# A change to a kernel

A Trainium2 kernel in raw Bass. Each change is traced through the code before it is run; then its result is given, and at the end why.

## The inputs

The reference program's inputs, by name, type and shape:

~~~text
x: float32 [12500, 48]
src: int32 [200000]
dst: int32 [200000]
edge_attr_32: float32 [200000, 32]
edge_attr_48: float32 [200000, 48]
L0_gnn_W1: float32 [128, 128]
L0_gnn_b1: float32 [128]
L0_gnn_W2: float32 [128, 48]
L0_gnn_b2: float32 [48]
L1_gnn_eps: float32 [1]
~~~

## The kernel

This version passes the check below. Parts that the changes do not touch are left out, as marked.

~~~python
import math
from contextlib import ExitStack
import concourse.bass as bass
from concourse import mybir
F32 = mybir.dt.float32
F32R = mybir.dt.float32r
I32 = mybir.dt.int32
U32 = mybir.dt.uint32
ALU = mybir.AluOpType
ACT = mybir.ActivationFunctionType
AX = mybir.AxisListType
N = 12500
D = 48
DE = 32
H = 128
E = 200000
P = 128
TILES = 4
GE = P * TILES
UNROLL = 4
WIN = 48
GROUPS = -(-E // GE)
ITERS = -(-GROUPS // UNROLL)
LAST = GROUPS - 1 - (ITERS - 1) * UNROLL
SLOTS = ITERS * UNROLL
EPAD = SLOTS * GE
HALVES = SLOTS // 2
CHUNKS = 10
CN = N // CHUNKS
CB = 10
NP = CN // CB
PAIRS = SLOTS // 2
PARTS = 2
RING = 8
TALL = P // 2
SUMS = 2 * D + 1
MSGW = 100
HB = CB // 2
PIECES = 2 * CHUNKS
EARLY = CHUNKS - 1
NORM_ITER = ITERS - 1 - 2 * EARLY
ACCW = P * ITERS
XROWS = N + 1
TROWS = -(-(XROWS + P) // P) * P
NORM_EPS = 1e-5
PLACED = 3
BANKS = 4
SPLIT_X = 8
FIRST_PICK, LAST_PICK = SPLIT_X + PIECES // 4 + 1, 2 * ITERS - 3
SPLIT_X1 = LAST_PICK
LAST_HALVES = ((EARLY - 1, 1), (EARLY, 1))
ROUND = 1.5 * 2 ** 23
FIRST = 4
LISTED, SPLITS = 3, 4
SRC_AT = PIECES * HB * D - SLOTS * TILES
def plan(rates, last_group):
    picks, units, done, begun = [], {}, 0, None
    for s, rate in rates:
        units[s] = []
        for n in range(math.ceil(done), math.ceil(done + rate)):
            at, end = s + (n - done) / rate, s + (n + 1 - done) / rate
            if n % CHUNKS == 0:
                begun = at
            units[s].append((n // CHUNKS, n % CHUNKS))
            if n % CHUNKS == CHUNKS - 1:
                select = math.ceil(end - 0.38)
                picks.append((select + 1, math.floor(begun - 1.9), select))
        done += rate
    kept = [p for p in picks if p[0] <= last_group]
    return kept, {s: [(q, c) for q, c in u if q < len(kept)] for s, u in units.items()}
def thirds_of(products):
    n = len(products)
    return [n * k // 3 - 1 for k in (1, 2, 3)] if n >= 3 else []
def plan_pairs(first, last):
    picks, units = [], {}
    for s in range(first, last, 4):
        for begin, end in ((s, s), (s + 1, s + 1), (s + 2, s + 3)):
            if end >= last:
                continue
            q, each = len(picks), CHUNKS // (end - begin + 1)
            for step in range(begin, end + 1):
                units[step] = [(q, (step - begin) * each + c) for c in range(each)]
            picks.append((2 * (end + 2) + 1, begin - 1, end + 1))
    return picks, units
AHEAD = 2
PLAN0, PRODUCTS0 = plan_pairs(FIRST_PICK, LAST_PICK)
PICK0_OF = {group: q for q, (group, _, _) in enumerate(PLAN0)}
PLAN, PRODUCTS = plan([(s, 10 if s < 0 else 8 if s < UNROLL * NORM_ITER else 7) for s in range(-AHEAD, GROUPS)], GROUPS - 1)
PICK_OF = {group: q for q, (group, _, _) in enumerate(PLAN)}
THIRDS0 = {u[k] for u in PRODUCTS0.values() for k in thirds_of(u)}
THIRDS = {u[k] for s, u in PRODUCTS.items() if s >= 0 for k in thirds_of(u)}
assert len(PICK_OF) == len(PLAN) and UNROLL * LISTED <= SLOTS and SLOTS % SPLITS == 0
assert CHUNKS * NP * CB == N and NP <= P and ACCW >= N and ITERS <= P and CB * D <= GE and WIN + D + DE == P
assert TROWS // P * D <= ACCW and UNROLL * GE <= SRC_AT
assert all(HB * D * (i - NORM_ITER + 1) <= SRC_AT + UNROLL * TILES * i for i in range(NORM_ITER, ITERS))
def build(nc, x, xT, src_tiles, dst_tiles, dst_groups, e32, e48, w1, w2, b1, b2, eps, ident, iota, center, normed,
          src_rows, src_columns, places, earlier, spare, out):
    ctx = ExitStack()
    with ctx:
        def sb(name, shape, dt=F32):
            return ctx.enter_context(nc.sbuf_tensor(name, shape, dt))
        def pb(name, shape, dt=F32):
            return ctx.enter_context(nc.psum_tensor(name, shape, dt))
        def sem(name):
            return ctx.enter_context(nc.semaphore(name))
        def sems(name, n):
            return [sem(f"{name}{k}") for k in range(n)]
        rows_dram = nc.dram_tensor("rows_dram", (SLOTS, P), F32, kind="Internal").ap()
        x1_dram = nc.dram_tensor("x1_dram", (N, D), F32, kind="Internal").ap()
        table = [nc.dram_tensor(f"table{n}_dram", (TROWS, D), F32, kind="Internal").ap() for n in range(2)]
        ident_sb = sb("ident_sb", [P, P])
        iota_sb = sb("iota_sb", [P, WIN])
        center0 = sb("center0", [SUMS, D])
        center1 = sb("center1", [SUMS, D])
        b2_mean = sb("b2_mean", [P, 1])
        w2_sb = sb("w2_sb", [H, D])
        b1_sb = sb("b1_sb", [H, 1])
        b2_sb = sb("b2_sb", [P, D])
        res_scale = sb("res_scale", [P, 1])
        norm_eps = sb("norm_eps", [P, 1])
        root_eps = sb("root_eps", [P, 1])
        zeros = sb("zeros", [P, 1])
        ones = sb("ones", [ITERS, P])
        low = sb("low", [ITERS, UNROLL])
        high = sb("high", [ITERS, UNROLL])
        base = sb("base", [ITERS, UNROLL])
        wide = sb("wide", [ITERS, UNROLL])
        normed_sb = sb("normed_sb", [ITERS, 1])
        late = sb("late", [ITERS, UNROLL])
        base_row = sb("base_row", [1, SLOTS], I32)
        n_wide = sb("n_wide", [1, 1])
        n_wide_i = sb("n_wide_i", [1, 1], I32)
        rel = sb("rel", [P, SLOTS, TILES])
        dst_t = rel[:, :, :].rearrange("p g t -> p (g t)").bitcast(I32)
        idx = sb("idx", [P, 2, TILES], U32)
        edge = sb("edge", [P, RING, TILES, P])
        hot = sb("hot", [P, UNROLL, TILES, WIN], F32R)
        x_win = sb("x_win", [P, UNROLL, TALL])
        w_edge = sb("w_edge", [P, UNROLL, H])
        edgeT = sb("edgeT", [P, UNROLL, GE])
        hT = sb("hT", [H, 2, GE])
        by_slot = edgeT[:, :, :].rearrange("p u e -> p (u e)")
        e48_sb = by_slot[:, GE:GE + UNROLL * TILES * D].rearrange("p (u t f) -> p u t f", u=UNROLL, t=TILES)
        pre1 = by_slot[:, GE + UNROLL * TILES * D:GE + 2 * UNROLL * TILES * D].rearrange("p (u t f) -> p u t f", u=UNROLL, t=TILES)
        msg = sb("msg", [P, UNROLL, TILES, MSGW], F32R)
        places_sb = sb("places_sb", [NP, CHUNKS])
        at_place = sb("at_place", [NP, PLACED, CHUNKS, P], F32R)
        place_row = sb("place_row", [NP, PLACED, P])
        col_place = sb("col_place", [P, SLOTS])
        spread = col_place[0:ITERS, :].rearrange("p (q c) -> p q c", c=UNROLL)
        col_rest = sb("col_rest", [P, SLOTS])
        picked = sb("picked", [P, D, CB])
        x1_parts = sb("x1_parts", [NP, CHUNKS, PARTS, CB * D], F32R)
        acc = sb("acc", [P, ACCW])
        zero_table = acc[:, 0:TROWS // P * D]
        staged_sb = sb("staged_sb", [P, CN])
        staged = staged_sb[0:SUMS, :]
        feats = sb("feats", [NP, PIECES, HB * D])
        resid_sb = sb("resid_sb", [P, PIECES * HB * D])
        resid = resid_sb[0:NP, :].rearrange("p (c n) -> p c n", c=PIECES)
        dst_g = resid_sb[0:ITERS, 0:UNROLL * GE].bitcast(I32)
        rows_sb = resid_sb[0:SLOTS // SPLITS, 0:SPLITS * P]
        src_all = resid_sb[:, SRC_AT:SRC_AT + SLOTS * TILES].bitcast(U32)
        square = sb("square", [NP, 2, HB * D])
        mean = sb("mean", [NP, PIECES, HB])
        var = sb("var", [NP, PIECES, HB])
        std = sb("std", [NP, PIECES, HB])
        rstd = sb("rstd", [NP, PIECES, HB])
        dst_idx = sb("dst_idx", [P, TILES], U32)
        dst_f = staged_sb[:, 2 * P:2 * P + TILES]
        w_full = sb("w_full", [P, H])
        earlier_sb = staged_sb[:, 0:P]
        spare_sb = sb("spare_sb", [P, 1])
        same = picked[:, :, :].rearrange("p f k -> p (f k)")[:, 0:P]
        same_earlier = picked[:, :, :].rearrange("p f k -> p (f k)")[:, P:2 * P]
        n_earlier = staged_sb[:, P + D:P + D + 1]
        to_spare = staged_sb[:, P + D + 1:P + D + 2]
        target = sb("target", [P, 1], U32)
        addend = staged_sb[:, P:P + D]
        ps_t = [pb(f"ps_t{k}", [P, GE]) for k in range(2)]
        ps_h = [pb(f"ps_h{k}", [H, GE]) for k in range(2)]
        ps_as = pb("ps_as", [P, H + 2 * WIN])
        ps_a = [ps_as[0:WIN, 0:H], ps_as[TALL:TALL + WIN, 0:H]]
        ps_s = [ps_as[0:SUMS, H + k * WIN:H + (k + 1) * WIN] for k in range(2)]
        ps_out = pb("ps_out", [P, 2 * TILES * D + CHUNKS])
        ps_m = ps_out[:, 0:2 * TILES * D].rearrange("p (g t f) -> p g t f", g=2, t=TILES)
        ps_iota = ps_out[:, 0:WIN]
        ps_places = ps_out[0:NP, 2 * TILES * D:]
        ps_nodes = pb("ps_nodes", [P, GE])
        ps_early = pb("ps_early", [P, CB * D])[:, :]
        ps_picked = [ps[:, 0:CB * D] for ps in (*ps_h, *ps_t)]
        ps_rows = ps_nodes[0:SLOTS // SPLITS, 0:SPLITS * P]
        ps_row, ps_merged = ps_t[1][:, 0:P], ps_h[1][:, 0:D]
        s_dst_g = sem("s_dst_g")
        s_dst_t = sem("s_dst_t")
        s_ident = sem("s_ident")
        s_normed = sem("s_normed")
        s_const = sem("s_const")
        s_set = sem("s_set")
        s_table = sem("s_table")
        s_spread = sem("s_spread")
        s_wide = sem("s_wide")
        s_windows = sem("s_windows")
        s_n_wide = sem("s_n_wide")
        s_known = sem("s_known")
        s_prologue = sem("s_prologue")
        s_general = sem("s_general")
        s_passed = sem("s_passed")
        s_xT = sem("s_xT")
        s_x = sem("s_x")
        s_x1 = sem("s_x1")
        s_out = sem("s_out")
        s_iota = sem("s_iota")
        s_first_src = sem("s_first_src")
        s_src = sem("s_src")
        s_listed = sem("s_listed")
        s_rows_x = sem("s_rows_x")
        s_turned = sem("s_turned")
        s_rows = sem("s_rows")
        s_rows_dram = sem("s_rows_dram")
        s_rel = sem("s_rel")
        s_dst_again = sem("s_dst_again")
        N_CONST = 17
        def layer_sems(n):
            per_slot = {"edges": 2 if n else RING // 2, "rows": RING, "row": PLACED, **({} if n else {"window": UNROLL})}
            counts = ("onehot", "awin", "stat", "trans", "edgeT", "pre", "h", "msgp", "sum", "high", "msg", "seg", "acc",
                      "parts", "zeroed", "places", "third", "ten", "picked", "staged", "nodes",
                      "resid", "square", "var", "std", "rstd", "norm")
            return {**{w: sems(f"s{n}_{w}", k) for w, k in per_slot.items()}, **{w: sem(f"s{n}_{w}") for w in counts}}
        def general_sems(n):
            counts = ("zeroed", "table", "idx", "edges", "dst", "rows", "trans", "edgeT", "pre", "h", "msgp", "sum",
                      "msg", "row", "same", "merged", "addend", "added", "step")
            return {w: sem(f"g{n}_{w}") for w in counts}
        S0, S1 = layer_sems(0), layer_sems(1)
        G0, G1 = general_sems(0), general_sems(1)
        block = ctx.enter_context(nc.Block())
        def wait_group(eng, s, i, u, back=0):
            if UNROLL * i + u - back < 0:
                return
            eng.wait_ge(s, i * UNROLL + (u - back + 1))
        def wait_count(eng, s, h, per, n):
            if isinstance(h, int) and per * h + n <= 0:
                return
            eng.wait_ge(s, h * per + n)
        def peeled(eng, body, count):
            body(0)
            with eng.Fori(1, count) as i:
                body(i)
        def chunk_of(i):
            late = i - NORM_ITER
            return divmod(late, 2) if 0 <= late < 2 * EARLY else None
        def layer(body, tail):
            for g in range(GROUPS + tail):
                i, u = divmod(g, UNROLL)
                body(i, u, chunk_of(i), chunk_of(i - 1))
        def layer_by_pairs(body):
            for p in range(HALVES + 3):
                body(p)
        def pair(p):
            return [g for g in (2 * p, 2 * p + 1) if p >= 0 and g < GROUPS]
        def wait_for(eng, s, g):
            if g >= 0:
                eng.wait_ge(s, g + 1)
        def piece_at(p, back):
            if p - back == 2 * ITERS - 5:
                return EARLY - 1, 1
            late = (p - back) // 2 - NORM_ITER
            return divmod(late, 2) if (p - back) % 2 == 0 and 0 <= late < 2 * EARLY - 1 else None
        def is_group(i, u):
            return 0 <= i * UNROLL + u < GROUPS
        def number(piece, after=0):
            return piece[0] * 2 + (piece[1] + after)
        def gathered(S, g):
            return TILES - 1 if g in (PICK_OF if S is S1 else PICK0_OF) else TILES
        def landed(S, g):
            return 16 * sum(gathered(S, k) for k in range(g % RING, g + 1, RING))
        def turns(q):
            return q // PLACED + 1
        def groups_of(i):
            return range(LAST + 1 if last_iteration(i) else UNROLL)
        def first_iteration(i):
            return isinstance(i, int) and i == 0
        def last_iteration(i):
            return isinstance(i, int) and i == ITERS - 1
        def first_nodes(eng, held, name, i):
            fresh = [eng.alloc_register(f"{name}{i}_{u}") for u in range(UNROLL)]
            eng.load(fresh, base_row[0:1, i * UNROLL:(i + 1) * UNROLL])
            values = [eng.snap(r, donate=True).with_bounds(min_val=0, max_val=N - WIN) for r in fresh]
            for r in held:
                eng.free_register(r)
            held[:] = fresh
            return values
        def by_width(eng, general, windowed):
            eng.wait_ge(s_known, 2)
            wide_groups = eng.value_load(n_wide_i[0:1, 0:1], min_val=0, max_val=SLOTS)
            with eng.If(wide_groups > 0):
                general()
            with eng.Else():
                windowed()
        def one(t, piece):
            return t[:, bass.ds(number(piece), 1)]
        def nodes_in_psum(piece):
            bank = ps_early if piece in LAST_HALVES else ps_nodes
            return bank[0:NP, 0:HB * D].unsqueeze(1)
        def chunks_of(nodes):
            return nodes.rearrange("p (c h) n -> p c (h n)", h=2)
        def by_chunk(sums):
            return sums[:, 0:N].rearrange("d (c n) -> d c n", c=CHUNKS)
        def by_node(dram):
            return dram.rearrange("(c p k) f -> p c (k f)", c=CHUNKS, p=NP)
        def store_chunk(sp, n, c):
            S, dram, nodes, done = ((S0, x1_dram, feats, s_x1), (S1, out, resid, s_out))[n]
            sp.wait_ge(S["norm"], number((c, 1), 1))
            sp.dma_start(by_node(dram)[:, bass.ds(c, 1)], chunks_of(nodes)[:, bass.ds(c, 1)]).then_inc(done, 16)
        @block.sync
        def _(sp):
            def load_e32(done, half, slot):
                sp.dma_start(edge[:, slot:slot + 2, :, 2 * D:P].rearrange("p g t f -> p (g t) f"),
                             e32[bass.ds(half, 1), :, :].rearrange("a p (t f) -> (a p) t f", f=DE)).then_inc(done, 16)
            def load_e48(done, half, slot):
                sp.dma_start(e48_sb[:, slot:slot + 2, :, :].rearrange("p g t f -> p (g t f)"),
                             e48[bass.ds(half, 1), :, :].rearrange("a p n -> (a p) n")).then_inc(done, 16)
# ... lines 323 to 327 left out
            def load_row(S, q, group):
                if q >= PLACED:
                    sp.wait_ge(S["places"], q - PLACED + 1)
                sp.dma_start(place_row[:, q % PLACED, :], rows_dram[group:group + 1, :].to_broadcast([NP, P])).then_inc(S["row"][q % PLACED], 16)
            def load_rows(steps):
                for q, (group, find, _) in enumerate(PLAN):
                    if find in steps:
                        load_row(S1, q, group)
            starts = []
            def loads0(p):
# ... lines 338 to 356 left out
                stored = i - NORM_ITER - 6
                if p % 2 == 1 and stored >= 0 and stored % 2 == 0:
                    store_chunk(sp, 0, stored // 2)
            def loads1(i, c):
# ... lines 361 to 367 left out
                if first_iteration(i):
                    for k in range((ITERS - 1 - NORM_ITER - 6) // 2 + 1, CHUNKS):
                        store_chunk(sp, 0, k)
                    load_rows(range(-1, 2))
                if c is not None:
                    store_chunk(sp, 1, c)
            def loads_and_stores():
                for i in range(1, ITERS):
                    stored = i - NORM_ITER - 3
                    loads1(i, stored // 2 if stored >= 0 and stored % 2 == 0 else None)
            def windowed():
                for p in range(3):
# ... lines 380 to 395 left out
            def general_layer(G, n):
                def loads(h):
                    wait_count(sp, G["added"], h, 32 * TILES, 0)
                    sp.dma_start(idx[:, 0:2, :].rearrange("p g t -> p (g t)"),
                                 src_tiles[:, bass.ds(h * 2 * TILES, 2 * TILES)]).then_inc(G["idx"], 16)
                    (load_e48 if n else load_e32)(G["edges"], h, 0)
                sp.wait_ge(G["zeroed"], 1)
                sp.dma_start(table[n].rearrange("(p r) f -> p (r f)", p=P), zero_table).then_inc(G["table"], 16)
                peeled(sp, loads, HALVES)
                sp.wait_ge(G["added"], 16 * TILES * SLOTS)
                sp.wait_ge(G["table"], 16)
                sp.dma_start(chunks_of(resid), by_node(table[n][0:N, :])).then_inc(G["table"], 16)
# ... lines 408 to 423 left out
        def _(pool):
            def gather(cols, rows_of, index, done):
                pool.indirect_dma_start(out=cols, out_offset=None, in_=rows_of,
                                        in_offset=bass.IndirectOffsetOnAxis(ap=index, axis=0)).then_inc(done, 16)
            def src_of(i, u, t):
                return src_all[:, (i * UNROLL + u) * TILES + t:(i * UNROLL + u) * TILES + t + 1]
            def thirds_before(products, step):
                return sum(len(thirds_of(u)) for s, u in products.items() if 0 <= s < step)
            def in_step(g, k):
                p = g // 2 - 2
                if k == 0:
                    wait_for(pool, S0["awin"], p)
                elif k == 1:
                    wait_for(pool, S0["msgp"], 2 * p - 4)
                elif k < 4:
                    wait_for(pool, S0["pre"], 2 * p - 4 + k)
                elif k < 7 and p >= 0 and thirds_of(PRODUCTS0.get(p, ())):
                    pool.wait_ge(S0["third"], thirds_before(PRODUCTS0, p) + k - 3)
            def in_thirds(g, t):
                step = g - 4
                if step >= 0 and t < 3 and thirds_of(PRODUCTS.get(step, ())):
                    pool.wait_ge(S1["third"], thirds_before(PRODUCTS, step) + t + 1)
            def gathers(S, rows_of, read, i):
                for u in groups_of(i):
                    g = i * UNROLL + u
                    if S is S1:
                        wait_for(pool, S[read], g - RING)
                    for t in range(gathered(S, g)):
                        if S is S0:
                            in_step(g, g % 2 * TILES + t)
                        else:
                            in_thirds(g, t)
                        gather(edge[:, g % RING, t, D:2 * D], rows_of, src_of(i, u, t), S["rows"][g % RING])
            pool.wait_ge(s_first_src, 16)
            gathers(S0, x, "trans", 0)
            def windowed():
                def others(S, rows_of, read):
                    for i in range(1, ITERS):
                        if S is S0 and i == FIRST:
                            pool.wait_ge(s_src, 16)
                        gathers(S, rows_of, read, i)
                others(S0, x, "trans")
                pool.wait_ge(s_x1, 16 * CHUNKS)
                gathers(S1, x1_dram, "sum", 0)
                others(S1, x1_dram, "sum")
# ... lines 469 to 486 left out
            def general():
                for u in range(UNROLL):
                    pool.wait_ge(S0["rows"][u], 16 * TILES)
                general_layer(G0, 0)
                pool.wait_ge(s_x1, 16 * CHUNKS)
                general_layer(G1, 1)
            by_width(pool, general, windowed)
        @block.scalar
        def _(act):
# ... lines 496 to 505 left out
            def squares(S, slot, centred):
                nc.scalar.activation(square[:, slot:slot + 1, :], centred, ACT.Square).then_inc(S["square"], 1)
            def deviations(S, c):
                act.wait_ge(S["var"], number(c, 1))
                nc.scalar.activation(one(std, c), one(var, c), ACT.Sqrt, bias=norm_eps[0:NP, :], scale=1.0 / D).then_inc(S["std"], 1)
            def squares_of_sums(n, S, c):
                act.wait_ge(S["resid" if n else "nodes"], number(c, 1))
                squares(S, c[1], one(resid, c) if n else nodes_in_psum(c))
            def stage(S, i, c):
                act.wait_ge(S["acc"], i * UNROLL)
                nc.scalar.activation(staged[:, :].unsqueeze(1), by_chunk(acc[0:SUMS, :])[:, bass.ds(c, 1), :], ACT.Copy).then_inc(S["staged"], 1)
            def steps0(p):
# ... lines 518 to 520 left out
                for g in pair(p - 2):
                    wait_for(act, S0["msgp"], pair(p - 2)[-1])
                    nc.scalar.activation(msg[:, g % UNROLL, :, 0:D], ps_m[:, g % 2, :, :], ACT.Copy).then_inc(S0["high"], 1)
                if piece_at(p, 5) is not None:
                    deviations(S0, piece_at(p, 5))
                for g in pair(p - 1):
# ... lines 527 to 530 left out
                c = piece_at(p, 3)
                if c is not None and c[1] == 0:
                    stage(S0, (p - 3) // 2, c[0])
                if piece_at(p, 4) is not None:
                    squares_of_sums(0, S0, piece_at(p, 4))
                if p == 2 * LISTED + 3:
                    act.wait_ge(s_turned, 1)
                    nc.scalar.activation(rows_sb, ps_rows, ACT.Copy).then_inc(s_rows, 1)
            def steps1(i, u, c, before):
                if before is not None and u == 1:
                    squares_of_sums(1, S1, before)
                if is_group(i, u):
                    wait_group(act, S1["sum"], i, u)
                    nc.scalar.activation(msg[:, u, :, 0:D], pre1[:, u, :, :], ACT.Relu).then_inc(S1["high"], 1)
                if c is not None and c[1] == 0 and u == 2:
                    stage(S1, i, c[0])
                if before is not None and u == 2:
                    deviations(S1, before)
            def windowed():
                for n, S in ((0, S0), (1, S1)):
                    if n == 0:
                        layer_by_pairs(steps0)
                        act.wait_ge(S0["msg"], GROUPS)
                        nc.scalar.activation(ps_iota, iota_sb[:, :], ACT.Copy).then_inc(s_iota, 1)
                    else:
                        layer(steps1, 0)
                    for h in range(2):
                        squares_of_sums(n, S, (EARLY, h))
                    for h in range(2):
                        deviations(S, (EARLY, h))
            def norm(S):
                for m in range(PIECES + 1):
                    if m < PIECES:
                        if m >= 2:
                            act.wait_ge(S["var"], m - 1)
                        act.wait_ge(S["resid"], m + 1)
                        squares(S, m % 2, one(resid, divmod(m, 2)))
                    if m >= 1:
                        deviations(S, divmod(m - 1, 2))
            def general_steps0(h):
                for u in range(2):
                    wait_count(act, G0["trans"], h, 2, u + 1)
                    nc.scalar.activation(edgeT[:, 0, :], ps_t[0][:, :], ACT.Copy).then_inc(G0["edgeT"], 1)
                    wait_count(act, G0["pre"], h, 2, u + 1)
                    nc.scalar.activation(hT[:, 0, :], ps_h[0][:, :], ACT.Relu, bias=b1_sb[:, :]).then_inc(G0["h"], 1)
            def general_steps1(h):
                for u in range(2):
                    wait_count(act, G1["sum"], h, 2, u + 1)
                    nc.scalar.activation(pre1[:, 1, :, :], pre1[:, 0, :, :], ACT.Relu).then_inc(G1["msg"], 1)
            def general():
                peeled(act, general_steps0, HALVES)
                norm(S0)
                peeled(act, general_steps1, HALVES)
                norm(S1)
# ... lines 585 to 589 left out
        def _(pe):
# ... lines 591 to 598 left out
            def sum_messages(S, g):
                if S is S1 and g % 2 == 0:
                    wait_for(pe, S["acc"], g - 1)
                wait_for(pe, S["msg"], g)
                for t in range(TILES):
                    last = nc.tensor.matmul(ps_s[g % 2], lhsT=msg[:, g % UNROLL, t, 0:SUMS], rhs=hot[:, g % UNROLL, t, :],
                                            start=(t == 0), stop=(t == TILES - 1))
                last.then_inc(S["seg"], 1)
            def output_layer(g):
                wait_for(pe, S0["h"], g)
                for t in range(TILES):
                    last = nc.tensor.matmul(ps_m[:, g % 2, t, :], lhsT=hT[:, g % 2, t * P:(t + 1) * P], rhs=w2_sb[:, :],
                                            start=True, stop=True)
                last.then_inc(S0["msgp"], 1)
            def turn_places():
                n = SLOTS // SPLITS
                pe.wait_ge(s_listed, 1)
                for k in range(SPLITS):
                    last = nc.tensor.transpose(ps_rows[:, k * P:(k + 1) * P], col_place[:, k * n:(k + 1) * n], ident_sb[:, :])
                last.then_inc(s_turned, 1)
            def transposes(g):
                pe.wait_ge(S0["rows"][g % RING], landed(S0, g))
                for t in range(TILES):
                    if t == 1:
                        pe.wait_ge(S0["window"][g % UNROLL], 16 * (g // UNROLL) + 16)
                    last = nc.tensor.transpose(ps_t[g % 2][:, t * P:(t + 1) * P], edge[:, g % RING, t, :], ident_sb[:, :])
                last.then_inc(S0["trans"], 1)
            def edges_there(p):
                pe.wait_ge(S0["edges"][p % (RING // 2)], 16 * (p // (RING // 2)) + 16)
            def steps0(p):
# ... lines 629 to 644 left out
                for g in pair(p - 2):
                    output_layer(g)
                if p >= 2 and pair(p + 1):
                    edges_there(p + 1)
                for g in pair(p - 1):
# ... lines 650 to 663 left out
                c = piece_at(p, 4)
                if c is not None:
                    pe.wait_ge(S0["staged"], c[0] + 1)
                    if c == (EARLY - 1, 1):
# ... lines 668 to 671 left out
            def steps1(i, u, c, before):
                if u % 2 == 0:
                    for back in (2, 1):
                        if is_group(i, u - back):
                            sum_messages(S1, i * UNROLL + u - back)
                if before is not None and u == 0:
                    pe.wait_ge(S1["staged"], before[0] + 1)
                    to_nodes(S1, staged, before)
                pick_rows(S1, PRODUCTS.get(i * UNROLL + u, ()), ps_picked)
            def pick_rows(S, products, banks):
                for q, c in products:
                    if c == 0:
                        if S is S0 and q > 0:
                            pe.wait_ge(S["picked"], 2 * q - 1)
                        pe.wait_ge(S["places"], q + 1)
                    for part in range(PARTS):
                        if part:
                            if (q, c) in (THIRDS0 if S is S0 else THIRDS):
                                last.then_inc(S["third"], 1)
                        last = nc.tensor.matmul(banks[q % len(banks)], lhsT=at_place[:, q % PLACED, c, :], rhs=x1_parts[:, c, part, :],
                                                start=(c == 0 and part == 0), stop=(c == CHUNKS - 1 and part == PARTS - 1))
                    if c == CHUNKS - 1:
                        last.then_inc(S["ten"], 1)
            def to_nodes(S, sums, c):
                for k in range(HB):
                    first = c[1] * HB + k
                    last = nc.tensor.matmul(nodes_in_psum(c)[:, 0, k * D:(k + 1) * D], lhsT=sums[:, first:first + (NP - 1) * CB + 1:CB],
                                            rhs=(center0 if S is S0 else center1)[:, :], start=True, stop=True)
                last.then_inc(S["nodes"], 1)
            def last_to_nodes(S):
                pe.wait_ge(S["acc"], GROUPS)
                for h in range(2):
                    pe.wait_ge(S["resid" if S is S1 else "norm"], 2 * EARLY - 1 + h)
                    to_nodes(S, acc[0:SUMS, EARLY * CN:N], (EARLY, h))
            def windowed():
                layer_by_pairs(steps0)
                last_to_nodes(S0)
                pe.wait_ge(S0["parts"], 2 * PARTS * PIECES)
                for step in range(-AHEAD, 0):
                    pick_rows(S1, PRODUCTS[step], ps_picked)
                layer(steps1, 2)
                last_to_nodes(S1)
            def merge_tiles(G, h, u):
                for t in range(TILES):
                    n = u * TILES + t
                    wait_count(pe, G["dst"], h, 2, u + 1)
                    wait_count(pe, G["same"], h, 2 * TILES, n)
                    nc.tensor.transpose(ps_row, dst_f[:, t:t + 1].to_broadcast([P, P]), ident_sb[:, :]).then_inc(G["row"], 1)
                    wait_count(pe, G["addend"], h, 2 * TILES, n)
                    wait_count(pe, G["msg"], h, 2, u + 1)
                    wait_count(pe, G["same"], h, 2 * TILES, n + 1)
                    nc.tensor.matmul(ps_merged, lhsT=same[:, :], rhs=pre1[:, 1, t, :], start=True, stop=True).then_inc(G["merged"], 1)
            def general_steps0(h):
                for u in range(2):
                    pe.wait_ge(G0["edges"], h * 16 + 16)
                    wait_count(pe, G0["rows"], h, 64 * TILES, (u + 1) * 32 * TILES)
                    for t in range(TILES):
                        last = nc.tensor.transpose(ps_t[0][:, t * P:(t + 1) * P], edge[:, u, t, :], ident_sb[:, :])
                    last.then_inc(G0["trans"], 1)
                    wait_count(pe, G0["edgeT"], h, 2, u + 1)
                    nc.tensor.matmul(ps_h[0][:, :], lhsT=w_full[:, :], rhs=edgeT[:, 0, :], start=True, stop=True).then_inc(G0["pre"], 1)
                    wait_count(pe, G0["h"], h, 2, u + 1)
                    for t in range(TILES):
                        last = nc.tensor.matmul(ps_m[:, 0, t, :], lhsT=hT[:, 0, t * P:(t + 1) * P], rhs=w2_sb[:, :], start=True, stop=True)
                    last.then_inc(G0["msgp"], 1)
                    merge_tiles(G0, h, u)
            def general_steps1(h):
                for u in range(2):
                    merge_tiles(G1, h, u)
            def general():
                pe.wait_ge(s_known, 2)
                peeled(pe, general_steps0, HALVES)
                peeled(pe, general_steps1, HALVES)
            by_width(pe, general, windowed)
        @block.vector
        def _(dve):
            def linked(s):
                count = [0]
                def link(ins):
                    count[0] += 1
                    ins.then_inc(s, 1)
                    dve.wait_ge(s, count[0])
                return link
            link = linked(s_prologue)
            nc.vector.memset(zeros[:, :], 0.0)
            nc.vector.memset(norm_eps[:, :], NORM_EPS)
            nc.vector.memset(x_win[:, :, :], 0.0)
            nc.vector.memset(center1[2 * D:SUMS, :], 0.0)
            link(nc.vector.memset(ones[:, :], 1.0))
            dve.sem_inc(s_set, 1)
            nc.vector.tensor_scalar(msg[:, :, :, 2 * D:SUMS].rearrange("p g t o -> p (g t o)"), norm_eps[:, :].to_broadcast([P, UNROLL * TILES]),
                                    0.0, 1.0, ALU.mult, ALU.add)
            dve.wait_ge(s_dst_g, 16)
            by_group = dst_g.rearrange("p (g e) -> p g e", g=UNROLL)
            link(nc.vector.tensor_reduce(low[:, :], by_group, AX.X, ALU.min))
            link(nc.vector.tensor_scalar(base[:, :], low[:, :], float(N - WIN), None, ALU.min))
            dve.wait_ge(s_ident, 16)
            nc.vector.tensor_tensor(spread[:, :, :], ident_sb[0:ITERS, 0:ITERS].unsqueeze(2).to_broadcast([ITERS, ITERS, UNROLL]),
                                    base[:, :].unsqueeze(1).to_broadcast([ITERS, ITERS, UNROLL]), ALU.mult).then_inc(s_spread, 1)
            dve.wait_ge(s_normed, 16)
            nc.vector.tensor_scalar(late[:, :], base[:, :], normed_sb[:, :], None, ALU.is_lt)
            link(nc.vector.tensor_reduce(high[:, :], by_group, AX.X, ALU.max))
            link(nc.vector.tensor_tensor(high[:, :], high[:, :], base[:, :], ALU.subtract))
            nc.vector.scalar_tensor_tensor(wide[:, :], high[:, :], float(WIN), late[:, :], ALU.is_ge, ALU.max).then_inc(s_wide, 1)
            dve.wait_ge(s_windows, 1)
            nc.vector.tensor_copy(base_row[:, :], ps_t[0][0:1, 0:SLOTS]).then_inc(s_known, 1)
            dve.wait_ge(s_n_wide, 1)
            link(nc.vector.tensor_reduce(n_wide[:, :], ps_t[1][0:1, 0:UNROLL], AX.X, ALU.add))
            nc.vector.tensor_copy(n_wide_i[:, :], n_wide[:, :]).then_inc(s_known, 1)
            dve.wait_ge(s_dst_t, 16)
            link(nc.vector.tensor_tensor(rel[:, :, :], dst_t.rearrange("p (g t) -> p g t", t=TILES),
                                         ps_t[0][:, 0:SLOTS].unsqueeze(2).to_broadcast([P, SLOTS, TILES]), ALU.subtract))
            dve.wait_ge(s_const, 16 * N_CONST)
            link(nc.vector.tensor_copy(ps_places, places_sb[:, :]))
            link(nc.vector.tensor_reduce(b2_mean[:, :], b2_sb[:, :], AX.X, ALU.add))
            link(nc.vector.tensor_scalar(b2_mean[:, :], b2_mean[:, :], 1.0 / D, None, ALU.mult))
            link(nc.vector.tensor_tensor(center0[2 * D:SUMS, :], b2_sb[2 * D:SUMS, :], b2_mean[2 * D:SUMS, :].to_broadcast([1, D]), ALU.subtract))
            link(nc.vector.tensor_scalar(res_scale[:, :], res_scale[:, :], 2.0, None, ALU.add))
            def list_places(step):
                places = col_place[:, 0:SLOTS]
                src_col = src_all.rearrange("p (g t) -> p g t", t=TILES)[:, :, TILES - 1]
                if step == 0:
                    dve.wait_ge(s_first_src, 16)
                    dve.wait_ge(s_src, 16)
                    link(nc.vector.tensor_scalar(places, src_col, 1.0 / CB, 0.5 / CB - 0.5, ALU.mult, ALU.add))
                elif step == 1:
                    link(nc.vector.tensor_scalar(places, places, ROUND, None, ALU.add))
                elif step == 2:
                    link(nc.vector.tensor_scalar(col_rest[:, :], places, -ROUND, -float(CB), ALU.add, ALU.mult))
                else:
                    nc.vector.tensor_tensor(col_rest[:, :], col_rest[:, :], src_col, ALU.add).then_inc(s_listed, 1)
            def onehots(g, rows, numbers):
                return nc.vector.tensor_tensor(rows, numbers.unsqueeze(1).to_broadcast([P, TILES, WIN]),
                                               rel[:, g:g + 1, :].rearrange("p g t -> p (g t)").unsqueeze(2)
                                               .to_broadcast([P, TILES, WIN]), ALU.is_equal)
            starts, held = [], []
            def accumulate(S, g):
                if g % UNROLL == 0:
                    starts[:] = first_nodes(dve, held, S["acc"].name, g // UNROLL)
                first = starts[g % UNROLL]
                if S is S1 or g % 2 == 1:
                    wait_for(dve, S["acc"], g - 1)
                if S is S1 and g % 2 == 0:
                    wait_for(dve, S["seg"], min(g + 1, GROUPS - 1))
                nc.vector.tensor_tensor(acc[0:SUMS, bass.ds(first, WIN)], acc[0:SUMS, bass.ds(first, WIN)], ps_s[g % 2], ALU.add).then_inc(S["acc"], 1)
            def low_part(S, g):
                slot = g % UNROLL
                high = msg[:, slot, :, 0:D].bitcast(F32)
                if S is S0:
                    nc.vector.tensor_tensor(msg[:, slot, :, D:2 * D], ps_m[:, g % 2, :, :], high, ALU.subtract).then_inc(S["msg"], 1)
                else:
                    nc.vector.scalar_tensor_tensor(msg[:, slot, :, D:2 * D], pre1[:, slot, :, :], 0.0, high, ALU.max, ALU.subtract).then_inc(S["msg"], 1)
            def offset_messages(p):
                if pair(p):
                    wait_for(dve, S0["high"], pair(p)[-1])
                for q, (_, find, _) in enumerate(PLAN0):
                    if find == p + 2:
                        find_places(S0, q)
                for g in pair(p):
                    low_part(S0, g)
            def place_windows(p):
                if not pair(p - 3):
                    wait_for(dve, S0["awin"], p)
                for g in pair(p):
                    nc.vector.tensor_copy(w_edge[0:WIN, g % UNROLL, :], ps_a[g % 2]).then_inc(S0["stat"], 1)
            def zero_sums(read, c, pieces=1):
                dve.wait_ge(read, c * pieces + pieces)
                nc.vector.tensor_copy(by_chunk(acc[0:SUMS, :])[:, bass.ds(c, 1), :], zeros[0:SUMS, :].unsqueeze(1).to_broadcast([SUMS, 1, CN])).then_inc(S0["zeroed"], 1)
            def steps0(p):
                for q, (_, _, select) in enumerate(PLAN0):
                    if select == p:
                        select_rows(S0, PLAN0, q, [ps_early])
                if p == 3:
                    dve.wait_ge(s_xT, 16 * CHUNKS)
                if pair(p - 3):
                    wait_for(dve, S0["seg"], pair(p - 3)[-1])
                if pair(p):
                    place_windows(p)
                for g in pair(p - 3):
                    accumulate(S0, g)
                if 2 * LISTED <= p < 2 * LISTED + 2:
                    for step in range(2):
                        list_places(2 * (p - 2 * LISTED) + step)
                for g in pair(p + 1):
                    onehots(g, edge[:, g % RING, :, 0:WIN], iota_sb[:, :]).then_inc(S0["onehot"], 1)
                if p == 0:
                    nc.vector.memset(acc[0:SUMS, 0:N], 0.0).then_inc(s_set, 1)
                if piece_at(p, 6) is not None:
                    divide(S0, piece_at(p, 6), in_psum(piece_at(p, 6)), feats)
                offset_messages(p - 2)
                if SPLIT_X <= p < SPLIT_X + PIECES // 4:
                    dve.wait_ge(s_rows_x, 16 * CHUNKS)
                    for m in range(4 * (p - SPLIT_X), 4 * (p - SPLIT_X) + 4):
                        split(divmod(m, 2), 0)
                c = piece_at(p, 4)
                if c is not None and c[1] == 1:
                    zero_sums(S0["staged"], c[0])
                if piece_at(p, 5) is not None:
                    sum_squares(S0, piece_at(p, 5))
                for m in range(2 * EARLY):
                    if p == (2 * ITERS + 1 if m == 2 * EARLY - 1 else max(SPLIT_X1 + m // 5, 2 * (NORM_ITER + m) + 6)):
                        split(divmod(m, 2), PIECES)
            def find_places(S, q):
                dve.wait_ge(S["row"][q % PLACED], 16 * turns(q))
                nc.vector.tensor_tensor(at_place[:, q % PLACED, :, :], place_row[:, q % PLACED, :].unsqueeze(1).to_broadcast([NP, CHUNKS, P]),
                                        ps_places.unsqueeze(2).to_broadcast([NP, CHUNKS, P]), ALU.is_equal).then_inc(S["places"], 1)
            def select_rows(S, picks, q, banks):
                group = picks[q][0]
                dve.wait_ge(S["ten"], q + 1)
                nc.vector.scalar_tensor_tensor(picked[:, :, :].rearrange("p f k -> p k f"),
                                               iota_sb[:, 0:CB].unsqueeze(2).to_broadcast([P, CB, D]),
                                               col_rest[:, group:group + 1], banks[q % len(banks)].rearrange("p (k f) -> p k f", f=D),
                                               ALU.is_equal, ALU.mult).then_inc(S["picked"], 1)
                dve.wait_ge(S["picked"], 2 * q + 1)
                nc.vector.tensor_reduce(edge[:, group % RING, TILES - 1, D:2 * D], picked[:, :, :], AX.X, ALU.add).then_inc(S["picked"], 1)
            def picks_of_step(step):
                for q, (_, _, select) in enumerate(PLAN):
                    if select == step:
                        select_rows(S1, PLAN, q, ps_picked)
                for q, (_, find, _) in enumerate(PLAN):
                    if find == step:
                        find_places(S1, q)
            def steps1(i, u, c, before):
                if is_group(i, u):
                    if i * UNROLL + u in PICK_OF:
                        dve.wait_ge(S1["picked"], 2 * PICK_OF[i * UNROLL + u] + 2)
                    if u % 2 == 0:
                        dve.wait_ge(S1["edges"][u // 2], i * 16 + 16)
                    g = i * UNROLL + u
                    dve.wait_ge(S1["rows"][g % RING], landed(S1, g))
                    nc.vector.tensor_tensor(pre1[:, u, :, :], edge[:, g % RING, :, D:2 * D], e48_sb[:, u, :, :], ALU.add).then_inc(S1["sum"], 1)
                if is_group(i, u + 1):
                    onehots(g + 1, hot[:, (u + 1) % UNROLL, :, :], ps_iota)
                if u % 2 == 0:
                    for back in (2, 1):
                        if is_group(i, u - back):
                            accumulate(S1, i * UNROLL + u - back)
                if is_group(i, u):
                    wait_for(dve, S1["high"], g)
                    low_part(S1, g)
                picks_of_step(i * UNROLL + u)
                if before is not None and u == 0:
                    add_residual(S1, before)
                if before is not None and u == 2:
                    sum_squares(S1, before)
                if before is not None and u == 3:
                    divide(S1, before, in_resid(before), resid)
            def as_nodes(t):
                return t.rearrange("p c (k f) -> p (c k) f", f=D)
            def flat(t):
                return t.rearrange("p c k -> p (c k)")
            def over_features(t):
                return flat(t).unsqueeze(2).to_broadcast([NP, HB, D])
            def add_residual(S, c):
                dve.wait_ge(S["nodes"], number(c, 1))
                nc.vector.scalar_tensor_tensor(one(resid, c), one(feats, c), res_scale[0:NP, :], nodes_in_psum(c),
                                               ALU.mult, ALU.add).then_inc(S["resid"], 1)
            def sum_squares(S, c):
                dve.wait_ge(S["square"], number(c, 1))
                nc.vector.tensor_reduce(flat(one(var, c)), as_nodes(square[:, c[1]:c[1] + 1, :]), AX.X, ALU.add).then_inc(S["var"], 1)
            def divide(S, c, centred, nodes):
                dve.wait_ge(S["std"], number(c, 1))
                nc.vector.reciprocal(one(rstd, c), one(std, c)).then_inc(S["rstd"], 1)
                dve.wait_ge(S["rstd"], number(c, 1))
                nc.vector.tensor_tensor(as_nodes(one(nodes, c)), centred, over_features(one(rstd, c)), ALU.mult).then_inc(S["norm"], 1)
            def in_psum(c):
                return as_nodes(nodes_in_psum(c))
            def in_resid(c):
                return as_nodes(one(resid, c))
            def split(c, done_before):
                x1, done = one(feats, c), S0["parts"]
                part = [x1_parts[:, bass.ds(c[0], 1), a, c[1] * HB * D:(c[1] + 1) * HB * D] for a in range(PARTS)]
                if done_before:
                    dve.wait_ge(S0["norm"], number(c, 1))
                nc.vector.tensor_scalar(part[0], x1, 0.0, None, ALU.add).then_inc(done, 1)
                dve.wait_ge(done, (done_before + number(c)) * PARTS + 1)
                nc.vector.tensor_tensor(part[1], x1, part[0].bitcast(F32), ALU.subtract).then_inc(done, 1)
            def windowed():
                for g in pair(0):
                    onehots(g, edge[:, g % RING, :, 0:WIN], iota_sb[:, :]).then_inc(S0["onehot"], 1)
                layer_by_pairs(steps0)
                dve.wait_ge(s_iota, 1)
                onehots(0, hot[:, 0, :, :], ps_iota)
                for h in range(2):
                    sum_squares(S0, (EARLY, h))
                for h in range(2):
                    divide(S0, (EARLY, h), in_psum((EARLY, h)), feats)
                picks_of_step(-4)
                for h in range(2):
                    split((EARLY, h), PIECES)
                picks_of_step(-3)
                picks_of_step(-2)
                zero_sums(S0["nodes"], EARLY, 2)
                picks_of_step(-1)
                dve.wait_ge(S0["zeroed"], CHUNKS)
                layer(steps1, 2)
                for h in range(2):
                    add_residual(S1, (EARLY, h))
                for h in range(2):
                    sum_squares(S1, (EARLY, h))
                for h in range(2):
                    divide(S1, (EARLY, h), in_resid((EARLY, h)), resid)
            def general_layer(G, S, n, link):
                per_half = [0]
                def steps(h):
                    count = [0]
                    def step(ins):
                        count[0] += 1
                        ins.then_inc(G["step"], 1)
                        wait_count(dve, G["step"], h, per_half[0], count[0])
                    for u in range(2):
                        dst_of = dst_t[:, bass.ds(h * (2 * TILES) + u * TILES, TILES)]
                        if n == 0:
                            step(nc.vector.tensor_scalar(dst_idx[:, :], dst_of, 0.0, None, ALU.add))
                        nc.vector.tensor_scalar(dst_f[:, :], dst_of, 0.0, None, ALU.add).then_inc(G["dst"], 1)
                        if n == 0:
                            wait_count(dve, G["msgp"], h, 2, u + 1)
                            nc.vector.tensor_tensor(pre1[:, 1, :, :], ps_m[:, 0, :, :], b2_sb[:, :].unsqueeze(1).to_broadcast([P, TILES, D]),
                                                    ALU.add).then_inc(G["msg"], 1)
                        else:
                            dve.wait_ge(G["edges"], h * 16 + 16)
                            wait_count(dve, G["rows"], h, 32 * TILES, (u + 1) * 16 * TILES)
                            nc.vector.tensor_tensor(pre1[:, 0, :, :], edge[:, u, :, D:2 * D], e48_sb[:, u, :, :], ALU.add).then_inc(G["sum"], 1)
                        for t in range(TILES):
                            m = u * TILES + t
                            wait_count(dve, G["dst"], h, 2, u + 1)
                            wait_count(dve, G["row"], h, 2 * TILES, m + 1)
                            nc.vector.tensor_scalar(same[:, :], ps_row, dst_f[:, t:t + 1], None, ALU.is_equal).then_inc(G["same"], 1)
                            wait_count(dve, G["same"], h, 2 * TILES, m + 1)
                            step(nc.vector.tensor_tensor(same_earlier[:, :], same[:, :], earlier_sb[:, :], ALU.mult))
                            step(nc.vector.tensor_reduce(n_earlier[:, :], same_earlier[:, :], AX.X, ALU.add))
                            step(nc.vector.tensor_tensor(to_spare[:, :], spare_sb[:, :], dst_f[:, t:t + 1], ALU.subtract))
                            step(nc.vector.scalar_tensor_tensor(to_spare[:, :], n_earlier[:, :], 0.0, to_spare[:, :], ALU.is_gt, ALU.mult))
                            wait_count(dve, G["added"], h, 32 * TILES, 16 * m)
                            step(nc.vector.tensor_tensor(target[:, :], to_spare[:, :], dst_f[:, t:t + 1], ALU.add))
                            wait_count(dve, G["merged"], h, 2 * TILES, m + 1)
                            nc.vector.tensor_copy(addend[:, :], ps_merged).then_inc(G["addend"], 1)
                    per_half[0] = count[0]
                def center(c):
                    r, f, m = one(resid, c), one(feats, c), one(mean, c)
                    if n == 0:
                        link(nc.vector.tensor_tensor(r, r, f, ALU.add))
                    else:
                        link(nc.vector.scalar_tensor_tensor(r, f, res_scale[0:NP, :], r, ALU.mult, ALU.add))
                    link(nc.vector.tensor_reduce(flat(m), as_nodes(r), AX.X, ALU.add))
                    link(nc.vector.tensor_scalar(m, m, 1.0 / D, None, ALU.mult))
                    nc.vector.tensor_tensor(as_nodes(r), as_nodes(r), over_features(m), ALU.subtract).then_inc(S["resid"], 1)
                nc.vector.memset(zero_table, 0.0).then_inc(G["zeroed"], 1)
                peeled(dve, steps, HALVES)
                dve.wait_ge(G["table"], 32)
                for m in range(PIECES + 1):
                    if m < PIECES:
                        center(divmod(m, 2))
                        sum_squares(S, divmod(m, 2))
                    if m >= 1:
                        last = divmod(m - 1, 2)
                        divide(S, last, in_resid(last), resid if n else feats)
            def general():
                link = linked(s_general)
                dve.sem_inc(s_rel, 1)
                dve.wait_ge(s_x, 16)
                dve.wait_ge(s_dst_again, 16)
                general_layer(G0, S0, 0, link)
                dve.wait_ge(s_x1, 16 * CHUNKS)
                general_layer(G1, S1, 1, link)
            by_width(dve, general, windowed)
def kernel(**inputs):
# ... lines 1039 to 1043 left out
    def padded_rows(a, rows, fill):
        out = np.full((rows,) + a.shape[1:], fill, a.dtype)
        out[:a.shape[0]] = a
        return out
    def by_halves(a):
        f = a.shape[1]
        a = padded_rows(a, EPAD, 0).reshape(HALVES, 2, P, TILES * f)
        return np.ascontiguousarray(a.transpose(0, 2, 1, 3)).reshape(HALVES, P, 2 * TILES * f)
    def by_tiles(a, fill):
        a = padded_rows(a, EPAD, fill).reshape(SLOTS, P, TILES)
        return np.ascontiguousarray(a.transpose(1, 0, 2)).reshape(P, SLOTS * TILES)
    picked_src = np.ascontiguousarray(by_tiles(src, 0).reshape(P, PAIRS, 2, TILES)[:, :, 1, TILES - 1])
    arrays = {
# ... lines 1057 to 1069 left out
        "iota": np.tile(np.arange(WIN, dtype=np.float32), (P, 1)),
# ... lines 1071 to 1079 left out
    args = [nc.dram_tensor(k, a.shape, mybir.dt.from_np(a.dtype), kind="ExternalInput").ap() for k, a in arrays.items()]
    out = nc.dram_tensor("out", (N, D), F32, kind="ExternalOutput").ap()
# ... lines 1082 to 1084 left out
~~~

## The check

Each version is built for the chip and then run in the instruction-level simulator with its race detector on. The run must end, and the outputs must be finite and agree with the reference within bounds. A version can fail by a data race, a semaphore race, a deadlock, NaN or inf, wrong values, a read of memory that it has not written, or a refusal by the build. The simulator fills memory that was never written with NaN and refuses most reads of bytes that still belong to an earlier tile.

## Change 1, to the kernel above

~~~diff
--- before.py
+++ after.py
@@ -63,7 +63,7 @@
                 begun = at
             units[s].append((n // CHUNKS, n % CHUNKS))
             if n % CHUNKS == CHUNKS - 1:
-                select = math.ceil(end - 0.38)
+                select = math.ceil(end + 0.62)
                 picks.append((select + 1, math.floor(begun - 1.9), select))
         done += rate
     kept = [p for p in picks if p[0] <= last_group]
~~~

### Trace

1. The diff has one hunk, in `plan`: `select = math.ceil(end - 0.38)` becomes `math.ceil(end + 0.62)`. `select` goes up by one. So does the pick's group, `select + 1`. `math.floor(begun - 1.9)`, the find step, does not move. `plan` feeds only `PLAN` (layer S1). Touched: `at_place` (3 slots), the four `ps_picked` banks, column 3 of `edge`, `col_rest`, `rows_dram` rows, and S1's `places`, `ten`, `picked`, `row`, `rows`. `plan_pairs`, and so S0, is untouched.

2. Numbers. GROUPS = 391, ITERS = 98, NORM_ITER = 79. The rate is 10 per step for steps -2 and -1, 8 up to step 315, then 7. Triples (group, find, select), before and after:
 - q=0 runs -2 to -1: (0,-4,-1) becomes (1,-4,0).
 - q=1 runs -1 to 0: (1,-3,0) becomes (2,-3,1).
 - q=2 runs 0 to 1.25: (2,-2,1) becomes (3,-2,2).
 - q=3 runs 1.25 to 2.5: (4,-1,3) becomes (5,-1,4).
 - q=4 runs 2.5 to 3.75: (5,0,4) becomes (6,0,5).

 Groups stay distinct, so `assert len(PICK_OF) == len(PLAN)` holds.

3. Do the gather counts still agree? `gathered` and `landed` both read `PICK_OF`. Group 0 now gathers four tiles and needs 64 on its `rows` semaphore; group 1 gathers three and needs 48. `load_row`, `col_rest[:, group:group + 1]` and the write to `edge[:, group % RING, TILES - 1, D:2 * D]` all take the new group. The consumer waits `S1["picked"]` for `2 * PICK_OF[...] + 2`, and select lies one step before that group. This part is consistent.

4. Can a PSUM bank of `ps_picked` be overwritten before it is selected? Pick q reuses the bank of q-4. For S1 `pick_rows` makes the PE wait only for `S["places"] >= q+1`, so it is enough that select(q-4) comes before find(q) in DVE program order. q=4: select(0)=0 and find(4)=0, and `picks_of_step` does selects before finds. q=7: select(3)=4, find(7)=floor(6.25-1.9)=4. At rate 8, with e the end of q-4, the comparison is ceil(e+0.62) against floor(e+1.85), which holds for every quarter; at rate 7 the gap is larger. `select_rows` waits for `picked` after its read, so the bank is free. No fault here.

5. Can `at_place` be overwritten while the PE still reads it? `find_places` writes `at_place[:, q % PLACED, :, :]` after only `dve.wait_ge(S["row"][q % PLACED], 16 * turns(q))`. The earlier readers are the matmuls of q-3, `lhsT=at_place[:, q % PLACED, c, :]`, whose end is marked by `S["ten"]`. The only DVE wait on `ten` is in `select_rows`. So select(q-3) must precede find(q). Before: select(0) and find(3) both at step -1, select first. Now find(3) is at step -1 and select(0) at step 0.

6. Does something else order q=0's matmuls before find(3)? The row load for q=3 waits `S["places"] >= 1`, a DVE increment from find(0), which the PE's reads do not enter. `zero_sums(S0["nodes"], EARLY, 2)` waits for `nodes` = 20, raised in `last_to_nodes(S0)`, which the PE issues before its picks. `S1["third"]` is raised only in products of steps >= 0 and reaches Pool, not this DVE write. The wait on `S0["zeroed"]` concerns DVE's own copies. Lines 361 to 367 of `loads1` are left out, but they stand on the sync queue; the printed PE code for q=0 and q=1 raises nothing except `ten`, on its last matmul, so sync could only inherit this order by waiting on `ten`.

7. Timing of that place. The PE starts q=0 only after `S0["parts"]` reaches 80, set by the two last splits. DVE then goes through find(1), find(2), `zero_sums` and find(3), while the PE runs 20 matmuls for q=0. The Trainium skill states that engines run in parallel and are ordered only by semaphores, so the write of slot 0 and those reads are unordered.

8. Is it only the start? At rate 8, with e the end of q-3, find(q) = floor(e+0.6) and select(q-3) = ceil(e+0.62). e=0 gives 0 and 1; 0.25 gives 0 and 1; 0.5 gives 1 and 2; 0.75 gives 1 and 2. Select is one step late on every phase, so the missing order repeats throughout the rate-8 stretch.

9. Could a deadlock come first? PE's wait on `places` rests on unmoved find steps, and select comes later than its products. No cycle appears.

10. Forecast: an unordered DVE write to `at_place` slot 0 by find(3) against PE reads for q=0, met at the start of layer S1. Wrong values could follow, but the race is missing order on every schedule and comes first.

Verdict before the run: it fails with a data race (chance of passing: 4 in 100).

### Result

The version failed with a data race.

~~~text
RaceCondition: Single-core race (core 0)
WRITE(at_place) without proper synchronization with prior op READ(at_place) which is PE instruction #8067, but this WRITE is only synchronized with PE instructions through #8065.
Prior Instruction I-30191 :  PE Matmult out=[dt.float32@ps_h0_set:[[512, 128], [1, 480]]] in=[dt.float32r@x1_parts_set+480:[[9600, 125], [1, 480]], dt.float32r@at_place_set:[[3840, 125], [1, 128]]] start_tensor_calc=False stop_tensor_calc=False tile_size=(128, 128) tile_position=(0, 0) 
Current Instruction I-45238 : DVE TensorTensor wait:S[s1_row0]>=32 out=[dt.float32r@at_place_set:[[3840, 125], [1, 1280]]] in=[dt.float32@place_row_set:[[384, 125], [0, 10], [1, 128]], dt.float32@ps_out_set+384:[[394, 125], [1, 10], [0, 128]]] op=AluOpType.is_equal  update:S[s1_places]++1
~~~

## Trying a fix

Step 5 found this fault: the DVE write is `find_places` for q=3 (`s1_row0` at 32, second turn of slot 0), and PE #8067 is a matmul of q=0 reading that slot. The write needs its own wait on `S["ten"]` for q-3.

~~~diff
--- before.py
+++ after.py
@@ -873,4 +873,6 @@
                         split(divmod(m, 2), PIECES)
             def find_places(S, q):
+                if q >= PLACED:
+                    dve.wait_ge(S["ten"], q - PLACED + 1)
                 dve.wait_ge(S["row"][q % PLACED], 16 * turns(q))
                 nc.vector.tensor_tensor(at_place[:, q % PLACED, :, :], place_row[:, q % PLACED, :].unsqueeze(1).to_broadcast([NP, CHUNKS, P]),
~~~

A count of q-2 on `ten` marks the last matmul of q-3, so each slot is rewritten after its reads, with the later select kept. The risk is a deadlock: at rate 8, find(q) is floor(e+0.6), never before the PE's last step for q-3, and that step needs DVE results of earlier steps only. In S0 the wait already holds through `select_rows`. Banks stay guarded by step 4's order; left-out lines are the remaining risk. Chance of passing: 92 in 100.

The patched version passed the check.

The run confirms that the wait on `S["ten"]` closes the race without a deadlock; the patched version was not run on a chip. It cures the fault and keeps the later select. DVE gives up running ahead of the PE's last matmul of q-3. The wait adds nothing in S0, or at S1 refills that `seg` already orders. No other place is shown to need mending, and the left-out lines stay unchecked by reading.

## Why change 1 failed

The deciding rule comes from the overview of the Trainium skill: engines are ordered only by semaphores, and unsynchronised access to the same memory is a real hazard. Before the change, the wait in `select_rows` for q=0 ran ahead of find(3) and covered all 20 matmuls. With it moved, the last DVE wait that reaches the PE is the one on `nodes`. A chip could load q=3's places for q=0's matmuls (not run).

The trace in hindsight. Steps 5 to 7 decided it: slot 0, q=0 against find(3), with 80 on `parts` and 20 on `nodes` recounted correctly.

Step 8 claims too much: "so the missing order repeats throughout the rate-8 stretch". Select is late on each phase, but `accumulate(S1, g)` also waits on `seg`. For q=7, find is at step 4 and q=4's last product at step 3. DVE's step 4 first waits `seg` >= 4, which PE raises after its step-3 products, so find(7) is ordered. Find(5) at step 1 is not, nor is any rate-8 refill whose e ends in .25, so the fault does return, but not at every refill.

Step 5's "So select(q-3) must precede find(q)" fails by the same wait, and the patched version passes without that precedence.

Step 1's "`plan` feeds only `PLAN`" is false too: the same call returns `PRODUCTS`, and the change pushes the last pick, q=305, from group 390 to 391, so it and its products are dropped. This plays no part in the reported race.

Step 6's "sync could only inherit this order by waiting on `ten`" is too narrow: a wait on any increment that the PE makes after q=0's last matmul, such as a later `third`, would carry it too. Step 6 left unseen lines of `loads1` open, and the result settles that they supply no order for find(3). The bank reuse closed in step 4 and the deadlock ruled out in step 9 are not reported, and the patched version passes with both as they stand.

To carry over. When a hand-computed schedule delays a consumer, check each ring the producer refills (here three `at_place` slots as well as four banks): find the semaphore wait that ordered the old readers before the refill, and whether it still comes first in the refilling engine's program, or another wait, direct or through another engine, gives the same order.
